# A change to a kernel

A Trainium2 kernel in raw Bass. Each change is traced through the code before it is run; then its result is given, and at the end why.

## The inputs

From the reference program:

~~~python
kernel_name = 'mk_sandwich_d1_jaxref_r8_69c598'
~~~

The reference program's inputs, by name, type and shape:

~~~text
L0_attn_x: float32 [1, 1024, 256]
L0_attn_W_dkv: float32 [256, 128]
L0_attn_W_dq: float32 [256, 128]
L0_attn_W_kr: float32 [256, 64]
L0_attn_W_qc: float32 [16, 128, 64]
L0_attn_W_qr: float32 [16, 128, 64]
L0_attn_W_uk: float32 [16, 128, 64]
L0_attn_W_uv: float32 [16, 128, 16]
L0_attn_W_o: float32 [256, 256]
L0_ffn_gate_W_packed: int32 [2048, 128]
L0_ffn_gate_scales: float32 [2048, 8]
L0_ffn_up_W_packed: int32 [2048, 128]
L0_ffn_up_scales: float32 [2048, 8]
L0_ffn_down_W_packed: int32 [256, 1024]
L0_ffn_down_scales: float32 [256, 64]
~~~

## The kernel

This version passes the check below. Parts that the changes do not touch are left out, as marked.

~~~python
import math
from contextlib import ExitStack
import numpy as np
import concourse.bass as bass
from concourse import mybir
F32 = mybir.dt.float32
F16 = mybir.dt.float16
BF16 = mybir.dt.bfloat16
I32 = mybir.dt.int32
ALU = mybir.AluOpType
ACT = mybir.ActivationFunctionType
AX = mybir.AxisListType
RMAX = bass.bass_isa.ReduceOp.max
T, E = 1024, 256
H, DKV, DC, DR, DH = 16, 128, 64, 64, 16
F = 2048
QB = 32
NB = T // 128
NT = F // 128
HG = 4
G = H // HG
U = NB * HG
EPS = 1e-5
GC = 0.7978845608028654
G3 = 0.044715
XS = 2.0 ** 11
WS = 2.0 ** 14
FS = 2.0 ** 11
CODE = 2.0 ** 14
IS = 2.0 ** -6
MASK = -1e38
def layer_kernel(nc, x, w_dkv, w_dq, w_kr, w_qc, w_qr, w_uk, w_uv, w_o, gate_w, gate_s, up_w, up_s,
                 down_w, down_s, rope_cos, rope_sin, out):
    with ExitStack() as ctx:
        def sb(name, shape, dt=F32):
            return ctx.enter_context(nc.sbuf_tensor(name, shape, dt))
        def sem(name):
            return ctx.enter_context(nc.semaphore(name))
        X = sb("X", [128, NB, E])
        XD = sb("XD", [128, 2, T], F16)
        CK = sb("CK", [128, 2, T], F16)
        WP = sb("WP", [128, 8192], F16)
        CA = sb("CA", [128, T])
        CB = sb("CB", [128, T])
        SS = sb("SS", [128, T])
        V = sb("V", [128, NB, H, DH + 1])
        QH = sb("QH", [128, 2, HG, T], F16)
        QL = sb("QL", [128, 2, HG, T], F16)
        KH = sb("KH", [128, 2, HG, T], F16)
        KL = sb("KL", [128, 2, HG, T], F16)
        PR = sb("PR", [128, 2, T])
        PT = sb("PT", [128, 2, HG, NB, 128])
        OT = sb("OT", [128, G, T])
        STG = sb("STG", [128, 2, 3, 512])
        WO = sb("WO", [128, 2, E])
        RAW = sb("RAW", [128, 2, 512], I32)
        BITS = sb("BITS", [128, 512], I32)
        DQ = sb("DQ", [128, 2, 1024])
        ident = sb("ident", [128, 128])
        identb = sb("identb", [128, 128], BF16)
        maskb = sb("maskb", [128, 128], BF16)
        ones = sb("ones", [128, 128])
        st6 = sb("st6", [128, NB, 6])
# ... lines 64 to 66 left out
        nrm = sb("nrm", [128, 32])
        mx = sb("mx", [128, 8])
        nb = sb("nb", [128, 8])
        SG = sb("SG", [128, 3, NT * 8])
        SM = sb("SM", [128, 8, NT])
        gx = sb("gx", [128, 16])
        rc = sb("rc", [128, 2, H])
        PS = ctx.enter_context(nc.psum_tensor("PS", [128, 8, 512], F32))
        pt = PT[:, :, :, :, :].rearrange("p a h b c -> p (a h b c)")
        xT = pt[:, 0:2048].rearrange("p (k t) -> p k t", k=2)
        CKV = pt[:, 2048:3072]
        r_qc = pt[:, 3072:4096].rearrange("p (h c) -> p h c", h=H)
        r_qr = pt[:, 4096:5120].rearrange("p (h c) -> p h c", h=H)
        r_uk = pt[:, 5120:6144].rearrange("p (h c) -> p h c", h=H)
        CF = pt[:, 6144:7168]
        w_dq_s = pt[:, 7168:7424].rearrange("p (k m) -> p k m", k=2)
        w_dkv_s = pt[:, 7424:7680].rearrange("p (k m) -> p k m", k=2)
        r_kr = pt[:, 7680:7808].rearrange("p (k m) -> p k m", k=2)
        ot = OT[:, :, :].rearrange("p g t -> p (g t)")
        WQ32 = ot[:, 0:2048].rearrange("p (h c) -> p h c", h=H)
        WUK32 = ot[:, 2048:3072].rearrange("p (q c) -> p q c", q=H // 2)
        w_uv_s = ot[:, 3072:3328].rearrange("p (h c) -> p h c", h=H)
        KR2 = ot[:, 3328:3584].rearrange("p (k m) -> p k m", k=2)
        KR2S = ot[:, 3584:3840].rearrange("p (k m) -> p k m", k=2)
        XN = PR[:, :, :].rearrange("p a (b c) -> p (a b) c", c=E)
        junk = STG[:, :, :, :].rearrange("p a b c -> p (a b c)")
        WQ = WP[:, 0:4096].rearrange("p (s h c) -> p s h c", s=2, h=H)
        WSW = WP[:, 4096:6144].rearrange("p (s q c) -> p s q c", s=2, q=H // 2)
        WUK = WP[:, 6144:8192].rearrange("p (s q c) -> p s q c", s=2, q=H // 2)
        WG = [q[:, 0, :, :].rearrange("p h t -> p (h t)").rearrange("p (k n) -> p k n", k=2)
              for q in (QH, QL)]
        WU = [q[:, 0, :, :].rearrange("p h t -> p (h t)").rearrange("p (k n) -> p k n", k=2)
              for q in (KH, KL)]
        WD = [WP[:, 4096 * s:4096 * (s + 1)].rearrange("p (n h) -> p n h", n=NT) for s in range(2)]
        X2 = pt[:, 0:2048].bitcast(F16).rearrange("p (s k t) -> p s k t", s=2, k=2)
        sq = pt[:, 2048:3072].rearrange("p (a t) -> p a t", a=2)
        inn = pt[:, 3072:4096].rearrange("p (a t) -> p a t", a=2)
        hg = pt[:, 4096:5120].rearrange("p (a t) -> p a t", a=2)
        itr = pt[:, 5120:6144].rearrange("p (a t) -> p a t", a=2)
        IH = pt[:, 6144:7680].bitcast(F16).rearrange("p (a s t) -> p a s t", a=3, s=2)
        AN = PR[:, 0, :].rearrange("p (a c) -> p a c", a=4)
        YB = PR[:, 1, :].rearrange("p (a c) -> p a c", a=4)
        AT = STG[:, 0, :, :].rearrange("p a c -> p (a c)")[:, 0:1024].rearrange(
            "p (a k t) -> p a k t", a=4, k=2)
        XN2 = STG[:, 1, :, :].rearrange("p a c -> p (a c)")[:, 0:1024].rearrange(
            "p (a c) -> p a c", a=4)
        NF, NR = nrm[:, 0:6], nrm[:, 8:14]
        DEN, rD, ESC, NESC, CEPS = (nrm[:, i:i + 1] for i in (16, 17, 18, 19, 20))
        f_dq, f_dkv, f_kr, f_q, f_uk, f_uv = (nrm[:, i:i + 1] for i in range(21, 27))
        tmp1, tmp2, tmp3 = (nrm[:, i:i + 1] for i in (27, 28, 29))
        GM, UM, GI, UI, K3, KT, KI = (SM[:, i, :] for i in range(7))
        ld_x, ld_w, ld_h, ld_rope, ld_wo, ld_s = (sem(s) for s in (
            "ld_x", "ld_w", "ld_h", "ld_rope", "ld_wo", "ld_s"))
        ld_raw = [sem("ld_raw0"), sem("ld_raw1")]
# ... lines 121 to 140 left out
        s_mx = sem("s_mx")
        s_ex = sem("s_ex")
        s_tp = sem("s_tp")
        s_te = sem("s_te")
        s_pv = sem("s_pv")
# ... lines 146 to 159 left out
        t_e = sem("t_e")
        t_st = sem("t_st")
        t_pw = sem("t_pw")
        t_y = sem("t_y")
        t_x = sem("t_x")
        t_xn = sem("t_xn")
        t_hi = sem("t_hi")
        t_lo = sem("t_lo")
        m_g, m_u, m_d = sem("m_g"), sem("m_u"), sem("m_d")
        m_sq, m_in, m_th, m_h, m_it, m_hi, m_lo = (sem(s) for s in (
            "m_sq", "m_in", "m_th", "m_h", "m_it", "m_hi", "m_lo"))
        s_out = sem("s_out")
        def bank(b, w=512):
            return PS[:, b, 0:w]
        def width(sb_):
            return (sb_ + 1) * 128
        def nbanks(i):
            return i // HG // 4 + 1
        def banks_before(n):
            g, i = divmod(n, U)
            return g * sum(nbanks(k) for k in range(U)) + sum(nbanks(k) for k in range(i))
        QJOBS = [(pr, hf, kind) for pr in range(HG // 2) for hf in range(2) for kind in "SABK"]
        CHUNKS = [(m, c) for m in range(2) for c in range(4)] + [(2, c) for c in range(4)]
        WJOBS = [(m, c, k) for m, c in CHUNKS for k in range(2)]
        job_at = [j * 3 // 2 for j in range(16)]
        wjob_at = [4 + j for j in range(24)]
        def aux_index(g, j):
            return 16 * g + j
        block = ctx.enter_context(nc.Block())
        @block.sync
        def _(sp):
            sp.dma_start(X[:, :, :], x.rearrange("o (b p) e -> p (o b) e", p=128)).then_inc(ld_x, 16)
            sp.dma_start(w_dq_s, w_dq.rearrange("(k p) m -> p k m", p=128)).then_inc(ld_w, 16)
            sp.dma_start(w_dkv_s, w_dkv.rearrange("(k p) m -> p k m", p=128)).then_inc(ld_w, 16)
# ... lines 194 to 211 left out
            for q, (m, c) in enumerate(CHUNKS):
                if q >= 2:
                    sp.wait_ge(s_bits, q - 1)
                if m < 2:
                    sp.dma_start(RAW[:, q % 2, :].rearrange("p (n w) -> p n w", n=4),
                                 (gw, uw)[m][:, 4 * c:4 * c + 4, :]).then_inc(ld_raw[q % 2], 16)
                else:
                    sp.dma_start(RAW[:, q % 2, :], dw[:, c // 2, 512 * (c % 2):512 * (c % 2 + 1)]
                                 ).then_inc(ld_raw[q % 2], 16)
# ... lines 221 to 226 left out
        def _(pool):
            nc.gpsimd.memset(ones[:, :], 1.0).then_inc(s_const, 1)
            nc.gpsimd.memset(powc[:, 0, :], -0.5).then_inc(s_const, 1)
            nc.gpsimd.memset(powc[:, 1, :], 0.5).then_inc(s_const, 1)
            nc.gpsimd.memset(ident[:, :], 0.0).then_inc(s_const, 1)
            nc.gpsimd.memset(identb[:, :], 0.0).then_inc(s_const, 1)
            nc.gpsimd.memset(maskb[:, :], 0.0).then_inc(s_const, 1)
            pool.wait_ge(s_const, 6)
            nc.gpsimd.affine_select(out=ident[:, :], in_=ident[:, :], compare_op=ALU.not_equal,
                                    fill=1.0, base=0, pattern=[[-1, 128]],
                                    channel_multiplier=1).then_inc(s_const, 1)
            nc.gpsimd.affine_select(out=identb[:, :], in_=identb[:, :], compare_op=ALU.not_equal,
                                    fill=1.0, base=0, pattern=[[-1, 128]],
                                    channel_multiplier=1).then_inc(s_const, 1)
            nc.gpsimd.affine_select(out=maskb[:, :], in_=maskb[:, :], compare_op=ALU.is_ge,
                                    fill=MASK, base=0, pattern=[[-1, 128]],
                                    channel_multiplier=1).then_inc(s_const, 1)
            pool.wait_ge(s_st, 1)
# ... lines 245 to 311 left out
            for s in range(NB + 3):
                if 0 <= s - 2 < NB:
# ... lines 314 to 321 left out
                    nc.gpsimd.tensor_tensor(rs[:, b:b + 1], rs[:, b:b + 1], powc[:, 0, 0:1],
                                            ALU.pow).then_inc(t_pw, 1)
            for k in range(2 * NT):
                pool.wait_ge(m_hi, k + 1)
                if k >= 3:
# ... lines 327 to 329 left out
            for b in range(NB):
# ... lines 331 to 333 left out
                pool.wait_ge(t_y, NB + b + 1)
                nc.gpsimd.tensor_tensor(X[:, b, :], X[:, b, :], YB[:, b % 4, :], ALU.add)\
                    .then_inc(t_x, 1)
        @block.scalar
        def _(act):
            act.wait_ge(ld_w, 112)
            for i, w in enumerate((w_dq_s, w_dkv_s, r_kr, r_qc, r_qr, r_uk)):
                n = w.shape[1] * w.shape[2]
                nc.scalar.activation(junk[:, 0:n].rearrange("p (a b) -> p a b", a=w.shape[1]), w,
                                     ACT.Square, accum_out=nrm[:, i:i + 1]).then_inc(s_sq, 1)
                act.wait_ge(s_sq, i + 1)
            for b in range(4):
                act.wait_ge(s_xtp, b + 1)
                hf, k = divmod(b, 2)
                nc.scalar.activation(xT[:, k, 512 * hf:512 * hf + 512], bank(b), ACT.Copy)\
                    .then_inc(s_xt, 1)
            act.wait_ge(s_wf, 2)
            nc.scalar.activation(WQ[:, 0, :, :], WQ32, ACT.Copy).then_inc(s_whi, 1)
            act.wait_ge(s_wf, 3)
            nc.scalar.activation(WUK[:, 0, :, :], WUK32, ACT.Copy).then_inc(s_whi, 1)
            for j in range(4):
                act.wait_ge(s_pj, j + 1)
                hf = j % 2
                dst = (XD, CK)[j // 2][:, 0, 512 * hf:512 * hf + 512]
                if j < 2:
                    nc.scalar.activation(dst, bank(4 + j), ACT.Copy).then_inc(s_phi, 1)
                else:
                    nc.scalar.activation(CKV[:, 512 * hf:512 * hf + 512], bank(4 + j), ACT.Copy)\
                        .then_inc(s_phi, 1)
                    nc.scalar.activation(dst, bank(4 + j), ACT.Copy).then_inc(s_phi, 1)
            def khi(g, j):
                pr, hf, _ = QJOBS[j]
                act.wait_ge(s_aux, aux_index(g, j) + 1)
                if g >= 2 and j == 3:
                    act.wait_ge(s_sc, U * (g - 1))
                for e, r in ((1, 0), (0, 64)):
                    nc.scalar.activation(KH[r:r + 64, g % 2, 2 * pr + e, 512 * hf:512 * hf + 512],
                                         PS[r:r + 64, 7, :], ACT.Copy, scale=1.0 / WS)\
                        .then_inc(s_ahi, 1)
            def whi(j):
                m, c, k = WJOBS[j]
                act.wait_ge(s_aux, 16 * G + j + 1)
                if j == 0:
                    act.wait_ge(s_sc, U * (G - 1))
                if m < 2:
                    nc.scalar.activation((WG, WU)[m][0][:, k, 512 * c:512 * c + 512], bank(7),
                                         ACT.Copy).then_inc(s_ahi, 1)
                else:
                    h, n0 = c // 2, 8 * (c % 2) + 4 * k
                    nc.scalar.activation(WD[0][:, n0:n0 + 4, 128 * h:128 * h + 128],
                                         bank(7).rearrange("p (n c) -> p n c", n=4), ACT.Copy)\
                        .then_inc(s_ahi, 1)
            def exps(n):
                i = n % U
                w = width(i // HG)
                act.wait_ge(s_nb, n + 1)
                if n >= 2:
                    act.wait_ge(s_tp, banks_before(n - 1))
                nc.scalar.activation(PR[:, n % 2, 0:w], PS[:, 2 * (n % 2):2 * (n % 2) + 2, :]
                                     .rearrange("p b c -> p (b c)")[:, 0:w], ACT.Exp,
                                     bias=nb[:, n % 8:n % 8 + 1], scale=ESC).then_inc(s_ex, 1)
            def evac(n):
                g, i = divmod(n, U)
                sb_, h = divmod(i, HG)
                u = g * NB + sb_
                if h == 0 and u >= 2:
                    act.wait_ge(s_pv, u - 1)
                for q in range(nbanks(i)):
                    act.wait_ge(s_tp, banks_before(n) + q + 1)
                    k = min(4, sb_ + 1 - 4 * q)
                    nc.scalar.activation(PT[:, u % 2, h, 4 * q:4 * q + k, :],
                                         bank(4 + (banks_before(n) + q) % 2, 128 * k)
                                         .rearrange("p (b c) -> p b c", c=128), ACT.Copy)\
                        .then_inc(s_te, 1)
            for j in (3, 7, 11, 15):
                khi(0, j)
            exps(0)
            exps(1)
            for g in range(G):
                for i in range(U):
                    n = g * U + i
                    evac(n)
                    if n + 2 < G * U:
                        exps(n + 2)
                    if g < G - 1 and i in job_at and QJOBS[job_at.index(i)][2] == "K":
                        khi(g + 1, job_at.index(i))
                    if g == G - 1 and i in wjob_at:
                        whi(wjob_at.index(i))
            for s in range(NB + 5):
                if 0 <= s - 1 < NB:
                    b = s - 1
                    act.wait_ge(t_b, b + 1)
                    nc.scalar.activation(AT[:, b % 4, :, :],
                                         bank(2 + b % 2, 256).rearrange("p (k t) -> p k t", k=2),
                                         ACT.Copy).then_inc(t_e, 1)
                if 0 <= s - 4 < NB:
                    b = s - 4
                    act.wait_ge(t_d, b + 1)
                    nc.scalar.activation(X2[:, 0, :, 128 * b:128 * b + 128],
                                         bank(6 + b % 2, 256).rearrange("p (k t) -> p k t", k=2),
                                         ACT.Copy).then_inc(t_hi, 1)
            for k in range(2 * NT):
                n = k % NT
                act.wait_ge(m_g, k + 1)
                if k >= 2:
                    act.wait_ge(m_in, k - 1)
                nc.scalar.activation(sq[:, k % 2, :], bank(k % 2), ACT.Square,
                                     scale=K3[:, n:n + 1]).then_inc(m_sq, 1)
                act.wait_ge(m_in, k + 1)
                nc.scalar.activation(inn[:, k % 2, :], inn[:, k % 2, :], ACT.Tanh,
                                     scale=KT[:, n:n + 1]).then_inc(m_th, 1)
                act.wait_ge(m_it, k + 1)
                if k >= 3:
                    act.wait_ge(m_d, k - 2)
                nc.scalar.activation(IH[:, k % 3, 0, :], itr[:, k % 2, :], ACT.Copy)\
                    .then_inc(m_hi, 1)
        @block.tensor
        def _(pe):
            def split_mm(out_, lhs, rhs, start=True, stop=True, check=True):
                nc.tensor.matmul(out_, lhs[0], rhs[0], start=start, stop=False,
                                 skip_group_check=not check)
                nc.tensor.matmul(out_, lhs[0], rhs[1], start=False, stop=False,
                                 skip_group_check=not check)
                return nc.tensor.matmul(out_, lhs[1], rhs[0], start=False, stop=stop,
                                        skip_group_check=not check)
            pe.wait_ge(s_const, 9)
            for hf in range(2):
                pe.wait_ge(s_xn, 4 * hf + 4)
                for k in range(2):
                    for b in range(4):
                        mm = nc.tensor.transpose(PS[:, 2 * hf + k, 128 * b:128 * b + 128],
                                                 XN[:, 4 * hf + b, 128 * k:128 * k + 128],
                                                 ident[:, :])
                    mm.then_inc(s_xtp, 1)
            pe.wait_ge(s_sq, 6)
# ... lines 469 to 480 left out
            for v in range(4):
                if v < 2:
                    pe.wait_ge(s_plo, v + 1)
                else:
                    pe.wait_ge(s_plo, 4)
                for a in range(2):
                    b = 2 * v + a
                    mm = nc.tensor.matmul(PS[:, 4 + v, 256 * a:256 * a + 256],
                                          CKV[:, 128 * b:128 * b + 128],
                                          w_uv_s.rearrange("p h c -> p (h c)"),
                                          start=True, stop=True)
                mm.then_inc(s_vp, 1)
            def qjob(g, j):
                pr, hf, kind = QJOBS[j]
                n = aux_index(g, j)
                if n >= 1:
                    pe.wait_ge(s_afr, n)
                q, cols = 2 * g + pr, slice(512 * hf, 512 * hf + 512)
                xd = (XD[:, 0, cols], XD[:, 1, cols])
                if kind == "S":
                    mm = split_mm(bank(7), (WSW[:, 0, q, :], WSW[:, 1, q, :]), xd)
                elif kind == "K":
                    mm = split_mm(bank(7), (WUK[:, 0, q, :], WUK[:, 1, q, :]),
                                  (CK[:, 0, cols], CK[:, 1, cols]))
                else:
                    h = 2 * q + (kind == "B")
                    mm = split_mm(bank(7), (WQ[:, 0, h, :], WQ[:, 1, h, :]), xd)
                mm.then_inc(s_aux, 1)
            def wjob(j):
                m, c, k = WJOBS[j]
                q = j // 2
                pe.wait_ge(s_afr, 16 * G + j)
                pe.wait_ge(s_deq, q + 1)
                for a in range(4):
                    if m < 2:
                        src = DQ[:, q % 2, 256 * a + 128 * k:256 * a + 128 * k + 128]
                    else:
                        src = DQ[:, q % 2, 128 * (4 * k + a):128 * (4 * k + a) + 128]
                    mm = nc.tensor.transpose(PS[:, 7, 128 * a:128 * a + 128], src, ident[:, :])
                mm.then_inc(s_aux, 1)
            def scores(n):
                g, i = divmod(n, U)
                sb_, h = divmod(i, HG)
                w = width(sb_)
                if n >= 2:
                    pe.wait_ge(s_ex, n - 1)
                if i == 0:
                    pe.wait_ge(s_qhi, 8 * (g + 1))
                    pe.wait_ge(s_qlo, 8 * (g + 1))
                    pe.wait_ge(s_afr, 16 * (g + 1))
                qs = [q[:, g % 2, h, 128 * sb_:128 * sb_ + 128] for q in (QH, QL)]
                for c in range((w + 511) // 512):
                    last = 512 * (c + 1) >= w
                    ks = [k[:, g % 2, h, 512 * c:min(w, 512 * c + 512)] for k in (KH, KL)]
                    o = PS[:, 2 * (n % 2) + c, 0:min(512, w - 512 * c)]
                    mm = split_mm(o, qs, ks, stop=not last)
                    if last:
                        mm = nc.tensor.matmul(o[:, o.shape[1] - 128:o.shape[1]], identb[:, :],
                                              maskb[:, :], start=False, stop=True)
                mm.then_inc(s_sc, 1)
            def transp(n):
                g, i = divmod(n, U)
                sb_ = i // HG
                pe.wait_ge(s_ex, n + 1)
                for q in range(nbanks(i)):
                    k = banks_before(n) + q
                    if k >= 2:
                        pe.wait_ge(s_te, k - 1)
                    for a in range(min(4, sb_ + 1 - 4 * q)):
                        b = 4 * q + a
                        mm = nc.tensor.transpose(PS[:, 4 + k % 2, 128 * a:128 * a + 128],
                                                 PR[:, n % 2, 128 * b:128 * b + 128], ident[:, :])
                    mm.then_inc(s_tp, 1)
            def pv(g, sb_):
                u = g * NB + sb_
                pe.wait_ge(s_te, banks_before(g * U + HG * sb_ + HG))
                pe.wait_ge(s_ov, u + 1)
                for b in range(sb_ + 1):
                    for h in range(HG):
                        mm = nc.tensor.matmul(PS[32 * h:32 * h + DH + 1, 6, 0:128],
                                              V[:, b, HG * g + h, :], PT[:, u % 2, h, b, :],
                                              start=(b == 0), stop=(b == sb_),
                                              tile_position=(0, 32 * h))
                mm.then_inc(s_pv, 1)
            pe.wait_ge(s_vs, 4)
            pe.wait_ge(s_plo, 6)
            pe.wait_ge(s_wlo, 2)
            pe.wait_ge(s_whi, 2)
            pe.wait_ge(s_wsw, 8)
            for j in range(16):
                qjob(0, j)
            scores(0)
            scores(1)
            for g in range(G):
                for i in range(U):
                    n = g * U + i
                    if g < G - 1 and i in job_at:
                        qjob(g + 1, job_at.index(i))
                    if g == G - 1 and i in wjob_at:
                        wjob(wjob_at.index(i))
                    transp(n)
                    if n + 2 < G * U:
                        scores(n + 2)
                    if i % HG == 0 and i > 0:
                        pv(g, i // HG - 1)
                pv(g, NB - 1)
            pe.wait_ge(ld_wo, 16)
            pe.wait_ge(s_ex, G * U)
            pe.wait_ge(s_te, banks_before(G * U))
            pe.wait_ge(s_afr, 16 * G + 24)
            pe.wait_ge(s_ov, G * NB + 1)
            for s in range(NB + 5):
                if s < NB:
                    b = s
                    if b >= 2:
                        pe.wait_ge(t_n, b - 1)
                    for g in range(G):
                        mm = nc.tensor.transpose(PS[:, b % 2, 128 * g:128 * g + 128],
                                                 OT[:, g, 128 * b:128 * b + 128], ident[:, :])
                    mm.then_inc(t_a, 1)
                if 0 <= s - 1 < NB:
# ... lines 602 to 605 left out
                    for k in range(2):
                        mm = nc.tensor.transpose(PS[:, 2 + b % 2, 128 * k:128 * k + 128],
                                                 AN[:, b % 4, 128 * k:128 * k + 128], ident[:, :])
                    mm.then_inc(t_b, 1)
                if 0 <= s - 2 < NB:
# ... lines 611 to 618 left out
                if 0 <= s - 4 < NB:
# ... lines 620 to 623 left out
                    for k in range(2):
                        mm = nc.tensor.transpose(PS[:, 6 + b % 2, 128 * k:128 * k + 128],
                                                 XN2[:, b % 4, 128 * k:128 * k + 128], ident[:, :])
                    mm.then_inc(t_d, 1)
            def down(k):
                c, n = divmod(k, NT)
                pe.wait_ge(m_hi, k + 1)
                pe.wait_ge(m_lo, k + 1)
                for a in range(4):
                    o = PS[:, 4 + 2 * c + a // 2, 256 * (a % 2):256 * (a % 2) + 256]
                    lh = [IH[:, k % 3, s, 128 * a:128 * a + 128] for s in range(2)]
                    mm = split_mm(o, lh, [WD[s][:, n, :] for s in range(2)],
                                  start=(n == 0 and a % 2 == 0), stop=(n == NT - 1), check=False)
                mm.then_inc(m_d, 1)
            pe.wait_ge(t_lo, NB)
            pe.wait_ge(t_y, NB)
            for k in range(2 * NT + 2):
                if k < 2 * NT:
                    c, n = divmod(k, NT)
                    xs = [[X2[:, s, kc, 512 * c:512 * c + 512] for s in range(2)]
                          for kc in range(2)]
                    for w, b0, done in ((WG, 0, m_g), (WU, 2, m_u)):
                        if k >= 2:
                            pe.wait_ge(m_h if b0 == 0 else m_it, k - 1)
                        for kc in range(2):
                            mm = split_mm(bank(b0 + k % 2),
# ... lines 650 to 655 left out
        def _(dve):
            chain = [0]
            def link(ins):
                chain[0] += 1
                ins.then_inc(s_v, 1)
                dve.wait_ge(s_v, chain[0])
            V_ = nc.vector
# ... lines 663 to 727 left out
            for j in range(4):
                hf = j % 2
                cols = slice(512 * hf, 512 * hf + 512)
                dve.wait_ge(s_phi, j + 1 if j < 2 else 2 + 2 * (j - 1))
                t = (XD, CK)[j // 2]
                V_.tensor_tensor(t[:, 1, cols], bank(4 + j), t[:, 0, cols], ALU.subtract)\
                    .then_inc(s_plo, 1)
            dve.wait_ge(ld_rope, 64)
            for hf in range(2):
# ... lines 737 to 746 left out
                for e in range(2):
                    r = slice(64 * e, 64 * e + 64)
                    for k, src in ((KH, hi), (KL, lo)):
                        for bf in range(2):
                            for pr in range(2):
                                i = V_.tensor_copy(k[r, bf, 2 * pr + e, cols], src[r, :])
                i.then_inc(s_plo, 1)
                dve.wait_ge(s_plo, 5 + hf)
# ... lines 755 to 761 left out
            def qwork(g, j):
                pr, hf, kind = QJOBS[j]
                n, m = aux_index(g, j), 4 * g + j // 4
                cols = slice(512 * hf, 512 * hf + 512)
                dve.wait_ge(s_aux, n + 1)
                if kind == "K":
                    dve.wait_ge(s_ahi, 2 * (m + 1))
                    for e, r in ((1, 0), (0, 64)):
                        i = V_.scalar_tensor_tensor(
                            out=KL[r:r + 64, g % 2, 2 * pr + e, cols], in0=PS[r:r + 64, 7, :],
                            scalar=1.0 / WS, in1=KH[r:r + 64, g % 2, 2 * pr + e, cols],
                            op0=ALU.mult, op1=ALU.subtract)
                    i.then_inc(s_afr, 1)
                    return
                k = "SAB".index(kind)
                if k == 0 and m >= 2:
                    dve.wait_ge(s_qlo, 2 * (m - 1))
                tab = (SS, CA, CB)[k]
                V_.tensor_tensor(STG[:, m % 2, k, :], bank(7), tab[:, cols], ALU.mult)\
                    .then_inc(s_afr, 1)
            def qhi(g, m):
                n = 4 * g + m
                pr, hf = m // 2, m % 2
                if g >= 2 and m == 0:
                    dve.wait_ge(s_sc, U * (g - 1))
                dve.wait_ge(s_rot, 2 * (n + 1))
                for e in range(2):
                    V_.tensor_copy(QH[:, g % 2, 2 * pr + e, 512 * hf:512 * hf + 512],
                                   STG[:, n % 2, 1 + e, :]).then_inc(s_qhi, 1)
            def maxima(n):
                i = n % U
                w = width(i // HG)
                dve.wait_ge(s_sc, n + 1)
                if n >= 8:
                    dve.wait_ge(s_ex, n - 7)
                V_.tensor_reduce(mx[:, n % 4:n % 4 + 1], PS[:, 2 * (n % 2):2 * (n % 2) + 2, :]
                                 .rearrange("p b c -> p (b c)")[:, 0:w], AX.X, ALU.max)\
                    .then_inc(s_mx, 1)
                dve.wait_ge(s_mx, n + 1)
                V_.tensor_scalar(nb[:, n % 8:n % 8 + 1], mx[:, n % 4:n % 4 + 1], NESC, None,
                                 ALU.mult).then_inc(s_nb, 1)
            def take_out(u):
                g, sb_ = divmod(u, NB)
                dve.wait_ge(s_pv, u + 1)
                V_.tensor_copy(OT[:, g, 128 * sb_:128 * sb_ + 128], PS[:, 6, 0:128])\
                    .then_inc(s_ov, 1)
            def scale_factors():
                dve.wait_ge(ld_s, 48)
                for m, dst in ((0, GM), (1, UM), (2, gx[:, 2:3])):
                    src = SG[:, m, :]
                    if m < 2:
                        src = src.rearrange("p (n b) -> p n b", b=8)
                    low = SM[:, 7, 0:dst.shape[1]]
                    link(V_.tensor_reduce(dst, src, AX.X, ALU.max))
                    link(V_.tensor_reduce(low, src, AX.X, ALU.min))
                    link(V_.scalar_tensor_tensor(out=dst, in0=low, scalar=-1.0, in1=dst,
                                                 op0=ALU.mult, op1=ALU.max))
                link(V_.tensor_scalar(SM[:, 0:2, :], SM[:, 0:2, :], 1e-6, None, ALU.max))
                link(V_.tensor_reduce(gx[:, 0:2], SM[:, 0:2, :], AX.X, ALU.max))
                V_.tensor_scalar(gx[:, 2:3], gx[:, 2:3], 1e-6, None, ALU.max).then_inc(s_sm, 1)
                link(V_.reciprocal(SM[:, 2:4, :], SM[:, 0:2, :]))
                dve.wait_ge(s_gm, 1)
                link(V_.reciprocal(gx[:, 8:11], gx[:, 4:7]))
                for m in range(2):
                    sv = SG[:, m, :].rearrange("p (n b) -> p n b", b=8)
                    link(V_.scalar_tensor_tensor(
                        out=sv, in0=sv, scalar=FS * CODE,
                        in1=SM[:, 2 + m, :].unsqueeze(2).broadcast_to([128, NT, 8]),
                        op0=ALU.mult, op1=ALU.mult))
                link(V_.tensor_scalar(SG[:, 2, :], SG[:, 2, :], gx[:, 10:11], FS * CODE, ALU.mult,
                                      ALU.mult))
                link(V_.tensor_scalar(K3, GM, math.sqrt(G3) / (XS * FS), None, ALU.mult))
                link(V_.tensor_scalar(KT, GM, GC / (XS * FS), None, ALU.mult))
                link(V_.tensor_tensor(KI, GM, UM, ALU.mult))
                link(V_.tensor_scalar(tmp1, gx[:, 8:9], gx[:, 9:10], None, ALU.mult))
                link(V_.tensor_scalar(KI, KI, tmp1, 0.5 * IS / (XS * FS) ** 2, ALU.mult, ALU.mult))
                link(V_.tensor_scalar(tmp2, tmp1, gx[:, 10:11], IS * FS, ALU.mult, ALU.mult))
                V_.tensor_scalar(CEPS, tmp2, tmp2, EPS, ALU.mult, ALU.mult).then_inc(s_sf, 1)
            def spread(q):
                raw = RAW[:, q % 2, :]
                y, t = (STG[:, 0, k, :].bitcast(I32) for k in range(2))
                if q == 0:
                    dve.wait_ge(s_qlo, 8 * G)
                dve.wait_ge(ld_raw[q % 2], 16 * (q // 2 + 1))
                link(V_.scalar_tensor_tensor(out=y, in0=raw, scalar=12, in1=raw,
                                             op0=ALU.logical_shift_left, op1=ALU.bitwise_or))
                link(V_.tensor_scalar(t, y, 0x00070007, 9, ALU.bitwise_and,
                                      ALU.logical_shift_left))
                link(V_.tensor_scalar(y, y, 0x00080008, 12, ALU.bitwise_and,
                                      ALU.logical_shift_left))
                if q >= 1:
                    dve.wait_ge(s_deq, q)
                V_.tensor_tensor(BITS[:, :], t, y, ALU.bitwise_or).then_inc(s_bits, 1)
            def wlo(j):
                m, c, k = WJOBS[j]
                dve.wait_ge(s_ahi, 8 * G + j + 1)
                if m < 2:
                    cols = slice(512 * c, 512 * c + 512)
                    w = (WG, WU)[m]
                    V_.tensor_tensor(w[1][:, k, cols], bank(7), w[0][:, k, cols], ALU.subtract)\
                        .then_inc(s_afr, 1)
                else:
                    h, n0 = c // 2, 8 * (c % 2) + 4 * k
                    V_.tensor_tensor(WD[1][:, n0:n0 + 4, 128 * h:128 * h + 128],
                                     bank(7).rearrange("p (n c) -> p n c", n=4),
                                     WD[0][:, n0:n0 + 4, 128 * h:128 * h + 128],
                                     ALU.subtract).then_inc(s_afr, 1)
            for m in range(4):
                for j in range(4 * m, 4 * m + 4):
                    qwork(0, j)
                qhi(0, m)
            maxima(0)
            maxima(1)
            scale_factors()
            for g in range(G):
                if g == G - 1:
                    spread(0)
                for i in range(U):
                    n = g * U + i
                    if n + 2 < G * U:
                        maxima(n + 2)
                    if g < G - 1:
                        if i in job_at:
                            j = job_at.index(i)
                            qwork(g + 1, j)
                            if j % 4 == 1 and j > 4:
                                qhi(g + 1, j // 4 - 1)
                        if i == 26:
                            qhi(g + 1, 3)
                    elif i in wjob_at:
                        j = wjob_at.index(i)
                        wlo(j)
                    if g == G - 1 and i % 2 == 1 and i // 2 + 1 < 12:
                        spread(i // 2 + 1)
                    if i % HG == 0 and i > 0:
                        take_out(g * NB + i // HG - 1)
                take_out(g * NB + NB - 1)
            def norm_stats(src, b, eps, done):
                link(V_.bn_stats(st6[:, b, :], src))
                link(V_.bn_aggr(mv[:, b, :], st6[:, b, :]))
                V_.tensor_scalar(rs[:, b:b + 1], mv[:, b, 1:2], eps, None, ALU.add)\
                    .then_inc(done, 1)
            for s in range(NB + 5):
                if s < NB:
                    b = s
# ... lines 907 to 909 left out
                    if b >= 4:
                        dve.wait_ge(t_b, b - 3)
                    V_.tensor_tensor(AN[:, b % 4, :].rearrange("p (h c) -> p h c", c=DH),
                                     t[:, :, 0:DH],
                                     rc[:, b % 2, :].unsqueeze(2).broadcast_to([128, H, DH]),
                                     ALU.mult).then_inc(t_n, 1)
                if 0 <= s - 2 < NB:
# ... lines 917 to 919 left out
                    dve.wait_ge(t_pw, 2 * b + 1)
                    V_.tensor_scalar(YB[:, b % 4, :], bank(4 + b % 2, 256), mv[:, b, 0:1],
                                     rs[:, b:b + 1], ALU.subtract, ALU.mult).then_inc(t_y, 1)
                    dve.wait_ge(t_x, b + 1)
# ... lines 924 to 931 left out
                if 0 <= s - 4 < NB:
# ... lines 933 to 935 left out
                    V_.tensor_tensor(X2[:, 1, :, cols],
                                     bank(6 + b % 2, 256).rearrange("p (k t) -> p k t", k=2),
                                     X2[:, 0, :, cols], ALU.subtract).then_inc(t_lo, 1)
            for k in range(2 * NT):
                n = k % NT
                dve.wait_ge(m_sq, k + 1)
                V_.scalar_tensor_tensor(out=inn[:, k % 2, :], in0=sq[:, k % 2, :], scalar=1.0,
# ... lines 943 to 955 left out
            for b in range(NB):
                o = PS[:, 4 + b // 2, 256 * (b % 2):256 * (b % 2) + 256]
                dve.wait_ge(m_d, NT * (b // 4 + 1))
                norm_stats(o, b, CEPS, t_st)
                dve.wait_ge(t_pw, 2 * NB + b + 1)
# ... lines 961 to 964 left out
_INS = ["L0_attn_x", "L0_attn_W_dkv", "L0_attn_W_dq", "L0_attn_W_kr", "L0_attn_W_qc", "L0_attn_W_qr",
        "L0_attn_W_uk", "L0_attn_W_uv", "L0_attn_W_o", "L0_ffn_gate_W_packed", "L0_ffn_gate_scales",
        "L0_ffn_up_W_packed", "L0_ffn_up_scales", "L0_ffn_down_W_packed", "L0_ffn_down_scales"]
def _rope_constants():
    half = DR // 2
    freqs = np.exp(np.arange(half, dtype=np.float32) * np.float32(-math.log(10000.0) / half))
    ang = (np.arange(T, dtype=np.float32)[None, :] * freqs[:, None].astype(np.float32))
    cos = (np.cos(ang.astype(np.float64)) / WS).astype(np.float32)
    sin = (np.sin(ang.astype(np.float64)) / WS).astype(np.float32)
    return np.concatenate([cos] * 4), np.concatenate([-sin, sin] * 2)
def kernel(**inputs):
# ... lines 976 to 982 left out
    for name, a in [(n, inputs[n]) for n in _INS] + [("rope_cos", cos), ("rope_sin", sin)]:
        a = _np.ascontiguousarray(a)
        arrays[f"in_{name}_dram"] = a
        args.append(nc.dram_tensor(f"in_{name}_dram", a.shape, _mybir.dt.from_np(a.dtype),
                                   kind="ExternalInput").ap())
    out = nc.dram_tensor("out_0_dram", (1, T, E), F32, kind="ExternalOutput").ap()
# ... lines 989 to 992 left out
~~~

## The check

Each version is built for the chip and then run in the instruction-level simulator with its race detector on. The run must end, and the outputs must be finite and agree with the reference within bounds. A version can fail by a data race, a semaphore race, a deadlock, NaN or inf, wrong values, a read of memory that it has not written, or a refusal by the build. The simulator fills memory that was never written with NaN and refuses most reads of bytes that still belong to an earlier tile.

## Change 1, to the kernel above

~~~diff
--- before.py
+++ after.py
@@ -48,7 +48,7 @@
         QL = sb("QL", [128, 2, HG, T], F16)
         KH = sb("KH", [128, 2, HG, T], F16)
         KL = sb("KL", [128, 2, HG, T], F16)
-        PR = sb("PR", [128, 2, T])
+        PR = sb("PR", [128, 4, 512])
         PT = sb("PT", [128, 2, HG, NB, 128])
         OT = sb("OT", [128, G, T])
         STG = sb("STG", [128, 2, 3, 512])
@@ -89,6 +89,7 @@
         KR2 = ot[:, 3328:3584].rearrange("p (k m) -> p k m", k=2)
         KR2S = ot[:, 3584:3840].rearrange("p (k m) -> p k m", k=2)
         XN = PR[:, :, :].rearrange("p a (b c) -> p (a b) c", c=E)
+        pr = PR[:, :, :].rearrange("p a c -> p (a c)")
         junk = STG[:, :, :, :].rearrange("p a b c -> p (a b c)")
         WQ = WP[:, 0:4096].rearrange("p (s h c) -> p s h c", s=2, h=H)
         WSW = WP[:, 4096:6144].rearrange("p (s q c) -> p s q c", s=2, q=H // 2)
@@ -104,8 +105,8 @@
         hg = pt[:, 4096:5120].rearrange("p (a t) -> p a t", a=2)
         itr = pt[:, 5120:6144].rearrange("p (a t) -> p a t", a=2)
         IH = pt[:, 6144:7680].bitcast(F16).rearrange("p (a s t) -> p a s t", a=3, s=2)
-        AN = PR[:, 0, :].rearrange("p (a c) -> p a c", a=4)
-        YB = PR[:, 1, :].rearrange("p (a c) -> p a c", a=4)
+        AN = pr[:, 0:1024].rearrange("p (a c) -> p a c", a=4)
+        YB = pr[:, 1024:2048].rearrange("p (a c) -> p a c", a=4)
         AT = STG[:, 0, :, :].rearrange("p a c -> p (a c)")[:, 0:1024].rearrange(
             "p (a k t) -> p a k t", a=4, k=2)
         XN2 = STG[:, 1, :, :].rearrange("p a c -> p (a c)")[:, 0:1024].rearrange(
@@ -169,6 +170,7 @@
         m_sq, m_in, m_th, m_h, m_it, m_hi, m_lo = (sem(s) for s in (
             "m_sq", "m_in", "m_th", "m_h", "m_it", "m_hi", "m_lo"))
         s_out = sem("s_out")
+        ps = PS[:, :, :].rearrange("p b c -> p (b c)")
         def bank(b, w=512):
             return PS[:, b, 0:w]
         def width(sb_):
@@ -178,6 +180,21 @@
         def banks_before(n):
             g, i = divmod(n, U)
             return g * sum(nbanks(k) for k in range(U)) + sum(nbanks(k) for k in range(i))
+        SMALL = U // 2
+        def after(i):
+            if i < HG:
+                return -2 + i // 2
+            if i < SMALL:
+                return i - HG
+            return {SMALL: SMALL - 3, SMALL + 1: SMALL - 1}.get(i, i - 2)
+        def slot(base, n):
+            i = n % U
+            w, a = width(i // HG), (i % HG if i < SMALL else 2 * (i % 2))
+            return base[:, 512 * a:512 * a + w]
+        LEAD = {i: [m for m in range(U + HG) if (after(m % U) + (m // U) * U) == i]
+                for i in range(-2, U)}
+        SOON = {i: [m for m in range(U + HG)
+                    if max(after(m % U) + (m // U) * U, m - 2) == i] for i in range(-2, U)}
         QJOBS = [(pr, hf, kind) for pr in range(HG // 2) for hf in range(2) for kind in "SABK"]
         CHUNKS = [(m, c) for m in range(2) for c in range(4)] + [(2, c) for c in range(4)]
         WJOBS = [(m, c, k) for m, c in CHUNKS for k in range(2)]
@@ -387,10 +404,10 @@
                 i = n % U
                 w = width(i // HG)
                 act.wait_ge(s_nb, n + 1)
-                if n >= 2:
-                    act.wait_ge(s_tp, banks_before(n - 1))
-                nc.scalar.activation(PR[:, n % 2, 0:w], PS[:, 2 * (n % 2):2 * (n % 2) + 2, :]
-                                     .rearrange("p b c -> p (b c)")[:, 0:w], ACT.Exp,
+                last = n - i + after(i)
+                if last >= 0:
+                    act.wait_ge(s_tp, banks_before(last + 1))
+                nc.scalar.activation(slot(pr, n), slot(ps, n), ACT.Exp,
                                      bias=nb[:, n % 8:n % 8 + 1], scale=ESC).then_inc(s_ex, 1)
             def evac(n):
                 g, i = divmod(n, U)
@@ -407,18 +424,19 @@
                         .then_inc(s_te, 1)
             for j in (3, 7, 11, 15):
                 khi(0, j)
-            exps(0)
-            exps(1)
+            for m in SOON[-2] + SOON[-1]:
+                exps(m)
             for g in range(G):
                 for i in range(U):
                     n = g * U + i
                     evac(n)
-                    if n + 2 < G * U:
-                        exps(n + 2)
                     if g < G - 1 and i in job_at and QJOBS[job_at.index(i)][2] == "K":
                         khi(g + 1, job_at.index(i))
                     if g == G - 1 and i in wjob_at:
                         whi(wjob_at.index(i))
+                    for m in SOON[i]:
+                        if g * U + m < G * U:
+                            exps(g * U + m)
             for s in range(NB + 5):
                 if 0 <= s - 1 < NB:
                     b = s - 1
@@ -432,16 +450,21 @@
                     nc.scalar.activation(X2[:, 0, :, 128 * b:128 * b + 128],
                                          bank(6 + b % 2, 256).rearrange("p (k t) -> p k t", k=2),
                                          ACT.Copy).then_inc(t_hi, 1)
-            for k in range(2 * NT):
+            def square(k):
                 n = k % NT
                 act.wait_ge(m_g, k + 1)
                 if k >= 2:
                     act.wait_ge(m_in, k - 1)
                 nc.scalar.activation(sq[:, k % 2, :], bank(k % 2), ACT.Square,
                                      scale=K3[:, n:n + 1]).then_inc(m_sq, 1)
+            square(0)
+            for k in range(2 * NT):
+                n = k % NT
                 act.wait_ge(m_in, k + 1)
                 nc.scalar.activation(inn[:, k % 2, :], inn[:, k % 2, :], ACT.Tanh,
                                      scale=KT[:, n:n + 1]).then_inc(m_th, 1)
+                if k + 1 < 2 * NT:
+                    square(k + 1)
                 act.wait_ge(m_it, k + 1)
                 if k >= 3:
                     act.wait_ge(m_d, k - 2)
@@ -522,8 +545,9 @@
                 g, i = divmod(n, U)
                 sb_, h = divmod(i, HG)
                 w = width(sb_)
-                if n >= 2:
-                    pe.wait_ge(s_ex, n - 1)
+                last = n - i + after(i)
+                if last >= 0:
+                    pe.wait_ge(s_ex, last + 1)
                 if i == 0:
                     pe.wait_ge(s_qhi, 8 * (g + 1))
                     pe.wait_ge(s_qlo, 8 * (g + 1))
@@ -532,7 +556,7 @@
                 for c in range((w + 511) // 512):
                     last = 512 * (c + 1) >= w
                     ks = [k[:, g % 2, h, 512 * c:min(w, 512 * c + 512)] for k in (KH, KL)]
-                    o = PS[:, 2 * (n % 2) + c, 0:min(512, w - 512 * c)]
+                    o = slot(ps, n)[:, 512 * c:min(w, 512 * c + 512)]
                     mm = split_mm(o, qs, ks, stop=not last)
                     if last:
                         mm = nc.tensor.matmul(o[:, o.shape[1] - 128:o.shape[1]], identb[:, :],
@@ -549,7 +573,8 @@
                     for a in range(min(4, sb_ + 1 - 4 * q)):
                         b = 4 * q + a
                         mm = nc.tensor.transpose(PS[:, 4 + k % 2, 128 * a:128 * a + 128],
-                                                 PR[:, n % 2, 128 * b:128 * b + 128], ident[:, :])
+                                                 slot(pr, n)[:, 128 * b:128 * b + 128],
+                                                 ident[:, :])
                     mm.then_inc(s_tp, 1)
             def pv(g, sb_):
                 u = g * NB + sb_
@@ -569,8 +594,8 @@
             pe.wait_ge(s_wsw, 8)
             for j in range(16):
                 qjob(0, j)
-            scores(0)
-            scores(1)
+            for m in LEAD[-2] + LEAD[-1]:
+                scores(m)
             for g in range(G):
                 for i in range(U):
                     n = g * U + i
@@ -579,8 +604,9 @@
                     if g == G - 1 and i in wjob_at:
                         wjob(wjob_at.index(i))
                     transp(n)
-                    if n + 2 < G * U:
-                        scores(n + 2)
+                    for m in LEAD[i]:
+                        if g * U + m < G * U:
+                            scores(g * U + m)
                     if i % HG == 0 and i > 0:
                         pv(g, i // HG - 1)
                 pv(g, NB - 1)
@@ -794,8 +820,7 @@
                 dve.wait_ge(s_sc, n + 1)
                 if n >= 8:
                     dve.wait_ge(s_ex, n - 7)
-                V_.tensor_reduce(mx[:, n % 4:n % 4 + 1], PS[:, 2 * (n % 2):2 * (n % 2) + 2, :]
-                                 .rearrange("p b c -> p (b c)")[:, 0:w], AX.X, ALU.max)\
+                V_.tensor_reduce(mx[:, n % 4:n % 4 + 1], slot(ps, n), AX.X, ALU.max)\
                     .then_inc(s_mx, 1)
                 dve.wait_ge(s_mx, n + 1)
                 V_.tensor_scalar(nb[:, n % 8:n % 8 + 1], mx[:, n % 4:n % 4 + 1], NESC, None,
@@ -870,16 +895,14 @@
                 for j in range(4 * m, 4 * m + 4):
                     qwork(0, j)
                 qhi(0, m)
-            maxima(0)
-            maxima(1)
+            for m in SOON[-2] + SOON[-1]:
+                maxima(m)
             scale_factors()
             for g in range(G):
                 if g == G - 1:
                     spread(0)
                 for i in range(U):
                     n = g * U + i
-                    if n + 2 < G * U:
-                        maxima(n + 2)
                     if g < G - 1:
                         if i in job_at:
                             j = job_at.index(i)
@@ -891,6 +914,9 @@
                     elif i in wjob_at:
                         j = wjob_at.index(i)
                         wlo(j)
+                    for m in SOON[i]:
+                        if g * U + m < G * U:
+                            maxima(g * U + m)
                     if g == G - 1 and i % 2 == 1 and i // 2 + 1 < 12:
                         spread(i // 2 + 1)
                     if i % HG == 0 and i > 0:
~~~

### Trace

1. The hunks in order.
 - `PR` becomes `[128, 4, 512]`, with the same bytes per partition.
 - `pr` is a new flat view of it, and `AN` and `YB` are cut from `pr`.
 - `ps` is a flat view of all eight PSUM banks.
 - `SMALL`, `after`, `slot`, `LEAD` and `SOON` are new.
 - `exps` has a new `s_tp` wait and new operands. The ACT loop now runs `exps` after `khi`/`whi`.
 - ACT's MLP loop issues `square(k + 1)` before the `m_it` wait.
 - `scores` has a new `s_ex` wait and a new output slot.
 - `transp` and `maxima` read through `slot`.
 - PE issues scores by `LEAD`. DVE issues maxima by `SOON`, after `qwork`/`wlo`.

2. Views. `XN` splits 512 into b=2, c=256, giving 4·2 = 8 blocks in the old byte order. `AN` = flat 0:1024 and `YB` = 1024:2048 equal the old `PR[:, 0]` and `PR[:, 1]`. No space is added.

3. Does the name `pr` get shadowed where the view is needed? `khi`, `qjob`, `qwork` and `qhi` bind it in their own functions. The `QJOBS` and comprehension variables stay inside the comprehensions. DVE's `for pr in range(2)` makes it local to DVE's function, but `maxima` uses only `ps`. ACT's printed function body does not assign it, so `exps` sees the view. PE's printed body does not assign it either, though some PE lines are left out. `last` in `scores` is rebound only after its wait has been issued.

4. The tables, with U=32 and SMALL=16.
 - `after`: 0,1→-2; 2,3→-1; 4..15→0..11; 16→13; 17→15; 18..31→16..29.
 - `LEAD`: [-2]=[0,1], [-1]=[2,3], [0]=[4], ..., [11]=[15], [12] empty, [13]=[16], [14] empty, [15]=[17], [16]=[18], ..., [29]=[31], [30]=[32,33], [31]=[34,35].
 - Each following group starts with its first four already issued and goes on with 4 at `LEAD[0]`. Every score is issued once and in order, so `s_sc` still counts n+1. In the last group the `< G * U` test drops 32..35.
 - `SOON`: m=16 gives max(13,14)=14; m=17 gives max(15,15)=15; m=32 gives 30; m=33 gives 31. m=34 would land at 32, outside the table, but the next group takes it as m=2 at `SOON[0]`, and 35 as m=3 at `SOON[1]`. So `SOON[i]` is always [i+2], and the order and count of maxima and exps are the former ones.

5. PSUM slots: can a score overwrite an unread one? Scores 0..15 use bank i%4, at most 512 wide; later ones use banks 0-1 or 2-3.
 - Score 4 in bank 0 waits `s_ex` ≥ 1, so exp 0 has finished.
 - Score 16 needs banks 0 and 1, last held by 12 and 13, and waits for 14 exps. Score 17 needs 14 and 15 and waits for 16.
 - Score 18 waits for exp 16.
 - At the group change, n=32 and 33 both have last=30, whose banks 0-1 they divide. n=34 and 35 have last=31.
 
 `exps(n)` waits `s_nb`, which follows `maxima(n)`, so the DVE read is also behind each wait. Every chunk `512 * c` starts a bank, so `start=True` clears only its own bank's bits. Column 2048 is never exceeded.

6. First use of banks 1 and 3 now comes at n=1 and n=3, where it used to come at n=16. Their earlier holders are the `XN` transposes, copied out by ACT under `s_xt`, and whatever the omitted projection lines put there. Before the first score PE waits `s_plo` ≥ 6, `s_vs`, `s_wlo`, `s_whi` and `s_wsw`. `s_plo` 5 and 6 come from DVE's last key copies, after the rope reads. The omitted lines decide the exact banks; the printed waits close both halves of the key work, and nothing printed contradicts that.

7. PR slots. `exps(n)` waits `s_tp` ≥ `banks_before(last + 1)`, i.e. `transp(last)` complete. exps(16) writes 0:640 over slots 12 and 13, last=13. exps(17) writes 1024:1664, last=15. exps(33) writes 512:640 inside 30's region, last=30. `banks_before(32)` = 48 = 16·1+16·2, right across the group edge. `transp` reads the same slot after `s_ex` ≥ n+1, and 128·b stays within width. No hole here.

8. Could the new order close a cycle? In trip i, PE does qjob, transp(i), LEAD scores, pv. DVE does qwork, qhi, wlo, maxima(i+2), spread, take_out. ACT does evac(i), khi, exps(i+2).
 - LEAD scores in trip i wait at most for exp i, which `transp(i)` already needed. maxima(i+2) needs a score issued by PE trip i or earlier: 17 at 15, 33 at 30, 34 at 31.
 - A K job on DVE needs khi of trip i, which needs evac(i), then transp(i), then exps(i) and maxima(i) of trip i-2. That points backwards.
 - exps(i+2) needs transp of at most i and DVE trip i.
 - In the last group `wlo` for job j=i-4 needs `whi` of the same trip and `s_deq`, fed by `spread(q)` from trip 2q-1, while job 2q runs at trip 2q+4. Dequant is left out, but its input comes earlier.
 - `pv` needs evac through i-1 and a take_out four trips older.
 - Score 32 at trip 30 needs `s_qhi`, sent by DVE trip 26, and `s_qlo` from the left-out rotation, which is fed by that trip.
 
 All edges go backwards.

9. Q/K buffers. Scores up to four ahead read group g+1's buffer. Only i=0 waits `s_qhi`, `s_qlo` and `s_afr`, but for the group's full counts, and scores 1..3 follow it on the queue. Rewriters wait `s_sc` of a whole group, so the early scores do not expose them. `nb` reuse still waits `s_ex` ≥ n-7.

10. MLP. `square(k + 1)` waits `m_g` ≥ k+2 and `m_in` ≥ k, so `sq` of k-1 has been read. Gate k+1 on PE needs `m_h` ≥ k, whose tanh k-1 was issued in ACT's earlier trip. Up k before it needs `m_it` ≥ k-1. The loop's two extra trips suggest down(k-2) at trip k, needing hi(k-2), also earlier; even down(k-1) would need only hi(k-1). So ACT's hi(k), now behind the square, is not needed. The last call is guarded by `k + 1 < 2 * NT`.

11. Does the reordered hi copy lose an ordering DVE leaned on? it(k) reuses `itr` of k-2. `m_sq` ≥ k+1 now comes from a square after hi(k-2) rather than after hi(k-1), and hi(k-2) is the one that matters. The Trainium skill gives ScalarE as strict FIFO. DVE's own waits there are left out. PSUM: square(k+1) reads bank (k+1)%2 while DVE on k uses the other gate bank, and h(k+1) follows `m_th`.

12. Weighing. No fault was found. The riskiest access is the slot change at i=16 and 17 and at the group edge; `{SMALL: SMALL - 3, SMALL + 1: SMALL - 1}` and the `-2 + i // 2` rule name exactly the last holders. What remains is the omitted users of banks 1 and 3 and the omitted MLP waits. The forecast is a pass.

Verdict before the run: it passes the check (chance of passing: 88 in 100).

### Result

The version passed the check.

## Why change 1 passed

A near version deadlocked:

~~~text
DeadlockException: Deadlock detected!
simulate(): machine quiescent with 20 timeline(s) still parked — deadlock:
  core 0 I-185: parked on SemWait { wait: SyncWait { sync_type: semaphore, id: 138, ant_name: Some("s_qhi"), wait_mode: sem_ge_imm, wait_value: Some(10), wait_reg: None }, receive_overhead_ns: 35 }
  core 0 I-1910: parked on SemWait { wait: SyncWait { sync_type: semaphore, id: 135, ant_name: Some("s_afr"), wait_mode: sem_ge_imm, wait_value: Some(20), wait_reg: None }, receive_overhead_ns: 29 }
[cut]
~~~

From that version to this one:

~~~diff
--- before.py
+++ after.py
@@ -431,11 +431,11 @@
                     n = g * U + i
                     evac(n)
-                    for m in SOON[i]:
-                        if g * U + m < G * U:
-                            exps(g * U + m)
                     if g < G - 1 and i in job_at and QJOBS[job_at.index(i)][2] == "K":
                         khi(g + 1, job_at.index(i))
                     if g == G - 1 and i in wjob_at:
                         whi(wjob_at.index(i))
+                    for m in SOON[i]:
+                        if g * U + m < G * U:
+                            exps(g * U + m)
             for s in range(NB + 5):
                 if 0 <= s - 1 < NB:
~~~

The easiest break is the order inside a trip, where ACT and DVE wait on each other. The change moves DVE's `maxima(i + 2)` behind `qwork` and `wlo`. A K job in `qwork` waits `s_ahi`, which `khi` raises; `wlo` waits on `whi`. `exps(i + 2)` waits `s_nb`, which that maxima raises.

ACT must therefore run `khi` and `whi` before `exps`. It does: `for m in SOON[i]` comes last in its trip.

The near version ran `exps` first. The first K job of group 1 is j=3, at trip 4. ACT waits in `exps(6)` for `s_nb`. DVE stands in `qwork(1, 3)` at `s_ahi` ≥ 10, ahead of `maxima(6)`. The `khi(1, 3)` that would raise `s_ahi` is behind `exps(6)`.

The message fits. `s_afr` 20 is the wait of `qjob(1, 4)`, met only once `qwork(1, 3)` finishes. `s_qhi` 10 needs `qhi(1, 0)`, issued after `qwork(1, 5)`. Both are likely victims; the ACT and DVE waits are not among the lines kept.

The kernel before the change also had `exps` ahead of `khi`, protected by DVE's `maxima(n + 2)` at the head of the trip. The deciding rule comes from the code: each queue's waits block what follows, so ACT may run `exps` ahead of `khi` and `whi` only where DVE runs that `maxima` ahead of `qwork` and `wlo`.

The trace in hindsight. The forecast was right. Step 8 decided it: "A K job on DVE needs khi of trip i, which needs evac(i)" holds because, as step 1 notes, `exps` now follows `khi`/`whi`. It did not say that the opposite ACT order would close the cycle.

Step 6 is off in one number: before the change bank 3 was first written by score 17, and only bank 1 by score 16; nothing turns on it. The tables, 48 transposed banks per group, the slots and the `s_ex` and `s_tp` thresholds recount correctly.

Step 6 rested on left-out projection lines for banks 1 and 3, step 8 on left-out dequant and rotation, steps 10 and 11 on left-out MLP lines. The pass settles these for the simulator only; it settles nothing about a chip.

To carry over. When work is moved within a loop trip on one engine's queue, list the waits now ahead of it and check that the engine raising them does not first wait for the moved work's own signal in that trip.
